# A change to a kernel

A Trainium2 kernel in raw Bass. Each change is traced through the code before it is run; then its result is given, and at the end why.

## The inputs

From the reference program:

~~~python
kernel_name = 'mk_flamingo_gated_d2_seqx_r8_2ea24b'
~~~

The reference program's inputs, by name, type and shape:

~~~text
x: float32 [32, 56, 128]
ctx_768: float32 [32, 1500, 96]
g_xattn: float32 [2]
g_ffn: float32 [2]
L0_xattn_ln1_g: float32 [128]
L0_xattn_ln1_b: float32 [128]
L0_xattn_ln2_g: float32 [96]
L0_xattn_ln2_b: float32 [96]
L0_xattn_Wq: float32 [128, 128]
L0_xattn_bq: float32 [128]
L0_xattn_Wk: float32 [96, 128]
L0_xattn_bk: float32 [128]
L0_xattn_Wv: float32 [96, 128]
L0_xattn_bv: float32 [128]
L0_xattn_Wo: float32 [128, 128]
L0_xattn_bo: float32 [128]
L0_ffn_k0: bool [256, 512]
L0_ffn_k1: bool [512, 512]
L0_ffn_k2: bool [512, 128]
L0_ffn_s0: float32 []
L0_ffn_s1: float32 []
L0_ffn_s2: float32 []
L1_xattn_Wq: float32 [128, 1024]
L1_xattn_Wk: float32 [96, 1024]
L1_xattn_Wv: float32 [96, 1024]
L1_xattn_Wo: float32 [1024, 128]
L1_xattn_bo: float32 [128]
L1_ffn_gate_kernel: float32 [128, 16]
L1_ffn_gate_bias: float32 [16]
L1_ffn_w_gate: float32 [16, 128, 64]
L1_ffn_w_up: float32 [16, 128, 64]
L1_ffn_w_down: float32 [16, 64, 128]
L1_ffn_sw_gate: float32 [128, 128]
L1_ffn_sw_up: float32 [128, 128]
L1_ffn_sw_down: float32 [128, 128]
~~~

## The kernel

This version passes the check below. Parts that the changes do not touch are left out, as marked.

~~~python
import concourse.bass as bass
from concourse import mybir
from contextlib import ExitStack
def flamingo_two_layer_kernel(nc, a, out):
    fp32, bf16, fp16, u8 = mybir.dt.float32, mybir.dt.bfloat16, mybir.dt.float16, mybir.dt.uint8
    ALU = mybir.AluOpType
    ACT = mybir.ActivationFunctionType
    AX = mybir.AxisListType
    NB, S, D = a["x"].shape
    NK, C = a["ctx_768"].shape[1:]
    C1 = C + 1
    TOK = NB * S
    G = 4
    GT = TOK // G
    GB = NB // G
    J = 12
    DJ = 8
    KP = NK // J
    H, DH = 16, 64
    HH = H // 2
    HQ = HH * S
    E0 = a["L0_xattn_Wq"].shape[1]
    MT = 112
    NT = GT // MT
    KC = NK // 3
    FF = a["L0_ffn_k1"].shape[0]
    FT = FF // 128
    NE = a["L1_ffn_w_gate"].shape[0]
    ME = a["L1_ffn_w_gate"].shape[2]
    NP = NE // 2
    EPS = 1e-05
    NREC = 7
    NPART = 3
    NGATE = 29
    STORE_AT = 2
    NU = NE // 2 + 1
    FILL_AT = (4, 5, 11, 12)
    FILL_EVAC = (7, 8, 14, 15)
    LEAD = 3
    ROW_AT = 8
    AHEAD = 7
    REDUCE_AT = AHEAD + 1
    ORDER = [NP] + list(range(NP))
    UN = 2 * J
    NATW = C1 + 1
    ctx = ExitStack()
    with ctx:
        def sb(name, shape, dt=fp32):
            return ctx.enter_context(nc.sbuf_tensor(name, shape, dt))
        def sem(name):
            return ctx.enter_context(nc.semaphore(name))
        def wait(eng, s, value):
            if not isinstance(value, int) or value > 0:
                eng.wait_ge(s, value)
        ps = ctx.enter_context(nc.psum_tensor("ps", [128, 8, 512], fp32))
        def bank16(n, dt):
            return ps[:, n, :].bitcast(dt)
        AU = sb("AU", [128, NB, 2, HQ])
        AUhi = AU[:, :, :, :].bitcast(bf16)
        AUlo = AU[:, :, :, :].bitcast(fp16)
        AUflat = AU[:, :, :, :].rearrange("p b h q -> p (b h q)")
        xT = sb("xT", [128, TOK])
        rstd = sb("rstd", [MT, G, NT])
        xn = sb("xn", [128, TOK])
        work = sb("work", [128, 2 * J * C + 4 * (J * NATW // 2) + 4 * (J * 128 // 2) + 4 * HQ + 4 * (HQ // 2)])
        def carver(flat, at):
            pos = [at]
            def carve(words, dt=fp32, rows=128):
                v = flat[0:rows, pos[0]:pos[0] + words]
                pos[0] += words
                return v if dt == fp32 else v.bitcast(dt)
            return carve
# ... lines 73 to 78 left out
        P = [carve(HQ, rows=KP) for _ in range(4)]
# ... lines 80 to 97 left out
        SLOT = 2 * HQ
# ... lines 99 to 111 left out
        U0 = carve(TOK, rows=C + NPART)
# ... lines 113 to 119 left out
        xh = carve(TOK // 2, bf16)
        xl = carve(TOK // 2, fp16)
# ... lines 122 to 161 left out
        recip = xn[:, TOK - NB * 2 * HQ // 128:TOK]
        mx = sb("mx", [MT, NT, 3])
        mneg = sb("mneg", [MT, NT], bf16)
        mx0 = sb("mx0", [S, 3])
        mneg0 = sb("mneg0", [128, 1], bf16)
        names = """x_in w_in row_in w1_in w2_in const prep_pe prep_ev prep_misc gates
            ln_mean ln_xc ln_sq ln_var ln_ve ln_rs ln_bc ln_xn
            x1 q0 qT a0 a0hi a0lo
            stA smA rsA shA x2 x2s natA_hi natA_lo fillA fevA maxA redA negA mtA rowA qkA expA ploA pvA uA
            sumB invB sumD invD recB bcB unB oB oTB yB ybB xB xh xl h1 r1 hlo1 h2 r2 hlo2 h3 xB2 aq ahi alo zrow
            natC_hi natC_lo fillC fevC maxC redC negC mtC rowC qkC expC ploC pvC uC
            sel recD bcD unD yh ydD xD score lg ge gate cT cTs gt up th zg zu cw moe dn fin tr ev out_done""".split()
        s = {n: sem("s_" + n) for n in names}
        s_rawA = [sem(f"s_rawA{n}") for n in range(4)]
        s_rawC = [sem(f"s_rawC{n}") for n in range(2)]
        ctx_v = a["ctx_768"].rearrange("b (p j) c -> b p (j c)", j=J)
        cvec = lambda n: a[n].rearrange("(p a) -> p a", a=1)
        rvec = lambda n: a[n].rearrange("(a p) -> a p", a=1)
        loads = [
# ... lines 181 to 207 left out
        def cols_of(g):
            return slice(g * GT, g * GT + GT) if isinstance(g, int) else bass.ds(g * GT, GT)
        def later(b, n):
            return not isinstance(b, int) or b + n < NB
        def stage_a_items(eng, body):
            for b in range(4):
                body(b, b)
            with eng.Fori(1, NB // 4 - 1) as i:
                for k in range(4):
                    body(4 * i + k, k)
            for b in range(NB - 4, NB):
                body(b, b % 4)
        def parts_of(width):
            return xn[:, 0:NPART * width].rearrange("p (n k) -> p n k", n=NPART)
        def truncated(v):
            return v.bitcast(bf16)[:, 1::2]
        block = ctx.enter_context(nc.Block())
        @block.sync
        def _(eng):
            for n, (dst, src) in enumerate(loads):
                eng.dma_start(dst, src).then_inc(s["w_in"] if n else s["x_in"], 16)
            for dst, src in loads3:
                eng.dma_start(dst, src).then_inc(s["w2_in"], 16)
            def load_a(b, k):
                wait(eng, s["natA_lo"], b - 3)
                eng.dma_start(raw[k], ctx_v[b]).then_inc(s_rawA[k], 16)
            for b in range(4):
                load_a(b, b)
            with eng.Fori(1, NB // 4) as i:
                for k in range(4):
                    load_a(4 * i + k, k)
            def rows_of(t, n):
                return t[C + n:C + n + 1, :].rearrange("a (p k) -> a p k", p=128)
            eng.wait_ge(s["uA"], NB)
            eng.dma_start(recip[:, 0:TOK // 128], rows_of(U0, 0)).then_inc(s["sumB"], 16)
            eng.wait_ge(s["recB"], NREC)
            for n in range(NPART):
                eng.dma_start(rows_of(U0, n), parts_of(TOK // 128)[:, n, :]).then_inc(s["invB"], 16)
            def load_c(b, k):
                wait(eng, s["natC_lo"], b - 1)
                eng.dma_start(raw[k], ctx_v[b]).then_inc(s_rawC[k], 16)
            eng.wait_ge(s["natA_lo"], NB)
            load_c(0, 0)
            load_c(1, 1)
            with eng.Fori(1, NB // 2) as i:
                for k in range(2):
                    load_c(2 * i + k, k)
            eng.wait_ge(s["uC"], 2 * NB)
            eng.dma_start(recip[:, :], rows_of(AUflat, 0)).then_inc(s["sumD"], 16)
            eng.wait_ge(s["recD"], NREC)
            for n in range(NPART):
                eng.dma_start(rows_of(AUflat, n), parts_of(2 * NB * HQ // 128)[:, n, :]).then_inc(s["invD"], 16)
            out_v = out.rearrange("b s d -> (b s) d").rearrange("(g t p) d -> g p t d", t=NT, p=MT)
            with eng.Fori(0, G) as g:
                eng.wait_ge(s["ev"], g + 1)
                eng.dma_start(out_v[g], ost).then_inc(s["out_done"], 16)
            eng.wait_ge(s["out_done"], 16 * G)
        @block.gpsimd
        def _(eng):
            n = 0
            for t, v in ((ones, 1.0), (mean_w, 1.0 / D), (nhalf, -0.5)):
# ... lines 269 to 281 left out
            eng.memset(mneg0[:, :], 0.0).then_inc(s["const"], 1)
            eng.memset(A0_hi[:, TOK:TOK + 128], 0.0).then_inc(s["const"], 1)
            n += 1 + 1 + 12 + 2
            eng.wait_ge(s["const"], n)
# ... lines 286 to 293 left out
            def layer_norms(k):
                for g in range(G):
                    eng.wait_ge(s["ln_ve"], G * k + g + 1)
                    eng.tensor_tensor(rstd[:, g, :], rstd[:, g, :], nhalf[0:MT, :].to_broadcast([MT, NT]), ALU.pow)\
                       .then_inc(s["ln_rs"], 1)
            layer_norms(0)
            layer_norms(1)
            def rstd_a(b, k):
                eng.wait_ge(s["smA"], 7 * b + 7)
                v = sm[k % 2][:, 4, :]
                eng.tensor_tensor(v, v, nhalf[0:KP, :].to_broadcast([KP, J]), ALU.pow).then_inc(s["rsA"], 1)
            def low_part(b, k, hi, lo):
                src = raw[k].rearrange("p (j c) -> p j c", j=J)
                eng.wait_ge(hi, b + 1)
                eng.tensor_tensor(nat_lo[k][:, :, 0:C], src, nat_hi[k][:, :, 0:C], ALU.subtract)\
                   .then_inc(lo, 1)
            def low_a(b, k):
                low_part(b, k, s["natA_hi"], s["natA_lo"])
            def body_a(b, k):
                if later(b, 2):
                    low_a(b + 2, (k + 2) % 4)
                if later(b, 4):
                    rstd_a(b + 4, k)
            rstd_a(0, 0)
            rstd_a(1, 1)
            low_a(0, 0)
            rstd_a(2, 2)
            low_a(1, 1)
            rstd_a(3, 3)
            stage_a_items(eng, body_a)
            layer_norms(2)
            layer_norms(3)
            eng.wait_ge(s["ln_xn"], 4 * G)
            for g in range(G):
                eng.memset(AU[C:C1, g * GB:g * GB + GB, :, :].rearrange("p b h q -> p (b h q)"), 0.0)\
                   .then_inc(s["zrow"], 1)
            eng.wait_ge(s["zrow"], G)
            low_part(0, 0, s["natC_hi"], s["natC_lo"])
            low_part(1, 1, s["natC_hi"], s["natC_lo"])
            with eng.Fori(1, NB // 2) as i:
                for k in range(2):
                    low_part(2 * i + k, k, s["natC_hi"], s["natC_lo"])
            eng.wait_ge(s["pvC"], UN * NB)
            eng.memset(pairsel, 1.0).then_inc(s["sel"], 1)
            eng.wait_ge(s["sel"], 1)
            eng.affine_select(out=pairsel, in_=pairsel, compare_op=ALU.is_ge, fill=0.0,
                              base=0, pattern=[[-NPART, NE], [0, ME]], channel_multiplier=1)\
               .then_inc(s["sel"], 1)
# ... lines 342 to 348 left out
        def _(eng):
# ... lines 350 to 355 left out
            def layer_norms(k):
                for g in range(G):
                    eng.wait_ge(s["ln_xc"], G * k + g + 1)
                    eng.activation(sqv[:, cols_of(g)], xc[:, cols_of(g)], ACT.Square).then_inc(s["ln_sq"], 1)
# ... lines 360 to 365 left out
            for g in range(G):
                eng.wait_ge(s["a0"], g + 1)
                eng.activation(A0_hi[0:C1, cols_of(g)], ps[0:C1, g, 0:GT], ACT.Copy).then_inc(s["a0hi"], 1)
            def fill_evac(src_bank, q, k, sig):
                T, dt = (T_hi, bf16) if q < 2 else (T_lo, fp16)
                src = bank16(src_bank, dt)[0:C1, 0:6 * 128].rearrange("p (j k) -> p j k", j=6)
                eng.activation(T[k][0:C1, 6 * (q % 2):6 * (q % 2) + 6, 0:KP], src[:, :, 0:KP], ACT.Copy)\
                   .then_inc(sig, 1)
            def high_part(k, sig):
                eng.activation(nat_hi[k][:, :, 0:C], raw[k].rearrange("p (j c) -> p j c", j=J), ACT.Copy)\
                   .then_inc(sig, 1)
            def fill_a(b, k, quarters):
                for q in quarters:
                    eng.wait_ge(s["fillA"], 4 * b + q + 1)
                    fill_evac((4, 7)[q % 2], q, k % 2, s["fevA"])
            def normalise(b, k):
                eng.wait_ge(s["shA"], b + 1)
                v, src = sm[k % 2], raw[k].rearrange("p (j c) -> p j c", j=J)
                for j in range(DJ, J):
                    ins = eng.activation(src[:, j, :], src[:, j, :], ACT.Identity, bias=v[:, 5, j:j + 1],
                                         scale=v[:, 4, j:j + 1])
                ins.then_inc(s["x2s"], 1)
            def high_a(b, k):
                eng.wait_ge(s["x2"], b + 1)
                eng.wait_ge(s["x2s"], b + 1)
                high_part(k, s["natA_hi"])
            def body_a(b, k):
                for u in range(2):
                    eng.wait_ge(s["qkA"], 2 * b + u + 1)
                    wait(eng, s["pvA"], b - 1)
                    slot = 2 * (k % 2) + u
                    eng.activation(P[slot][:, 0:6 * S], ps[0:KP, u, 0:6 * S], ACT.Exp).then_inc(s["expA"], 1)
# ... lines 398 to 402 left out
                eng.wait_ge(s["pvA"], b + 1)
                eng.activation(U0[0:C1, bass.ds(b * S, S)], ps[0:C1, 3, 0:S], ACT.Copy).then_inc(s["uA"], 1)
                if later(b, 2):
                    fill_a(b + 2, (k + 2) % 4, (0, 1))
            normalise(0, 0)
            high_a(0, 0)
            normalise(1, 1)
            high_a(1, 1)
            fill_a(0, 0, (0, 1, 2, 3))
            fill_a(1, 1, (0, 1))
            stage_a_items(eng, body_a)
            for g in range(G):
                eng.wait_ge(s["oB"], g + 1)
                eng.activation(qT[:, cols_of(g)], ps[:, 4 + g, 0:GT], ACT.Identity, bias=bvA[:, :])\
                   .then_inc(s["oTB"], 1)
            for g in range(G):
                eng.wait_ge(s["yB"], g + 1)
                eng.activation(yb[:, cols_of(g)], ps[:, g, 0:GT], ACT.Identity, bias=bo0).then_inc(s["ybB"], 1)
            layer_norms(2)
            for g in range(G):
                eng.wait_ge(s["ln_xn"], 2 * G + g + 1)
                eng.activation(xh[:, cols_of(g)], xn[:, cols_of(g)], ACT.Copy).then_inc(s["xh"], 1)
            def relus(g, bank, tiles, done, sig, scale):
                for m in range(FT):
                    eng.wait_ge(done, FT * g + m + 1)
                    eng.activation(tiles[:, m, :], ps[:, bank + m, 0:GT], ACT.Relu, scale=scale).then_inc(sig, 1)
            relus(0, 0, hf[0], s["h1"], s["r1"], sx[:, 0:1])
            for g in range(G):
                if g >= 2:
                    eng.wait_ge(s["h3"], g - 1)
                relus(g, 4, hf[2 + g % 2], s["h2"], s["r2"], sx[:, 1:2])
                if g + 1 < G:
                    relus(g + 1, 0, hf[(g + 1) % 2], s["h1"], s["r1"], sx[:, 0:1])
            layer_norms(3)
            with eng.Fori(0, G) as g:
                for h in range(H):
                    eng.wait_ge(s["aq"], H * g + h + 1)
                    dst = AUhi[0:C, bass.ds(g * GB, GB), h // HH, (h % HH) * S:(h % HH) * S + S]
                    eng.activation(dst, ps[0:C, h % 8, 0:GT].rearrange("p (b q) -> p b q", b=GB), ACT.Copy)\
                       .then_inc(s["ahi"], 1)
            def u_evac(b, h):
                eng.wait_ge(s["pvC"], UN * b + J * (h + 1))
                eng.activation(AU[0:C1, b, h, :], ps[0:C1, 3 + h, 0:HQ], ACT.Copy).then_inc(s["uC"], 1)
            def high_c(b, k):
                eng.wait_ge(s_rawC[k], 16 * (b // 2) + 16 if isinstance(b, int) else b * 8 + (16 - 8 * k))
                wait(eng, s["pvC"], UN * (b - 1))
                high_part(k, s["natC_hi"])
            def body_c(b, k, first, last):
                for u in range(UN):
                    slot = u % 4
                    eng.wait_ge(s["qkC"], UN * b + u + 1)
                    wait(eng, s["pvC"], UN * b + u - 3)
                    eng.activation(P[slot][:, :], ps[0:KP, u % 3, 0:HQ], ACT.Exp).then_inc(s["expC"], 1)
                    if u == LEAD and not first:
                        u_evac(b - 1, 1)
                        if not last:
                            high_c(b + 1, 1 - k)
                    if u == J + LEAD:
                        u_evac(b, 0)
                    if u in FILL_EVAC and not last:
                        q = FILL_EVAC.index(u)
                        eng.wait_ge(s["fillC"], 4 * (b + 1) + q + 1)
                        fill_evac(7, q, 1 - k, s["fevC"])
            high_c(0, 0)
            high_c(1, 1)
            for q in range(4):
                eng.wait_ge(s["fillC"], q + 1)
                fill_evac(7, q, 0, s["fevC"])
            body_c(0, 0, True, False)
            with eng.Fori(0, NB // 2 - 1) as i:
                body_c(2 * i + 1, 1, False, False)
                body_c(2 * i + 2, 0, False, False)
            body_c(NB - 1, 1, False, True)
            u_evac(NB - 1, 1)
            with eng.Fori(0, G) as g:
                eng.wait_ge(s["yh"], H * g + H)
                eng.activation(ydm, ps[:, 4, 0:GT], ACT.Identity, bias=bo1).then_inc(s["ydD"], 1)
# ... lines 480 to 482 left out
            def store(g):
                eng.wait_ge(s["tr"], g + 1)
                eng.activation(ost, ps[0:MT, 6, :].rearrange("p (t d) -> p t d", t=NT), ACT.Copy)\
                   .then_inc(s["ev"], 1)
            def experts(g, first):
                for i in range(NU):
                    eng.wait_ge(s["gt"], NU * g + max(i, 1) + 1)
                    eng.activation(tnh[i % 2], ps[:, 3 * (i % 2), 0:GT], ACT.Tanh, scale=0.5)\
                       .then_inc(s["th"], 1)
                    if i == 1:
                        eng.wait_ge(s["cT"], g + 1)
                        eng.activation(combT, bank16(6, bf16)[0:NPART * NE, 0:GT], ACT.Copy).then_inc(s["cTs"], 1)
                    if i == STORE_AT + 1 and not first:
                        store(g - 1)
                if not first:
                    eng.wait_ge(s["out_done"], 16 * g)
# ... lines 499 to 503 left out
        def _(eng):
            ev = [0]
            def take():
                eng.wait_ge(s["prep_pe"], ev[0] + 1)
                ev[0] += 1
                return ps[:, ev[0] % 2, :]
# ... lines 510 to 545 left out
            def layer_norms(k, src, src_ready=None):
                for g in range(G):
                    eng.wait_ge(s["ln_mean"], G * k + g + 1)
                    eng.tensor_tensor(xc[:, cols_of(g)], src[:, cols_of(g)], ps[:, g, 0:GT], ALU.subtract)\
                       .then_inc(s["ln_xc"], 1)
                for g in range(G):
                    eng.wait_ge(s["ln_var"], G * k + g + 1)
                    eng.tensor_scalar(rstd[:, g, :], ps[0:MT, 4 + g, 0:NT], EPS, None, ALU.add)\
                       .then_inc(s["ln_ve"], 1)
                for g in range(G):
                    eng.wait_ge(s["ln_bc"], G * k + g + 1)
                    eng.tensor_tensor(xn[:, cols_of(g)], xc[:, cols_of(g)], ps[:, g, 0:GT], ALU.mult)\
                       .then_inc(s["ln_xn"], 1)
# ... lines 559 to 590 left out
            def normalise(b, k):
                eng.wait_ge(s["rsA"], b + 1)
                v, src = sm[k % 2], raw[k].rearrange("p (j c) -> p j c", j=J)
                eng.scalar_tensor_tensor(v[:, 5, :], v[:, 0, :], -1.0, v[:, 4, :], ALU.mult, ALU.mult)\
                   .then_inc(s["shA"], 1)
                for j in range(DJ):
                    ins = eng.tensor_scalar(src[:, j, :], src[:, j, :], v[:, 0, j:j + 1], v[:, 4, j:j + 1],
                                            ALU.subtract, ALU.mult)
                ins.then_inc(s["x2"], 1)
            def maxima_a(b):
                for c in range(3):
                    eng.wait_ge(s["maxA"], 3 * b + c + 1)
                    eng.tensor_reduce(mx0[:, c:c + 1], ps[0:S, 5 + c % 2, 0:KC], AX.X, ALU.max)\
                       .then_inc(s["redA"], 1)
                eng.wait_ge(s["redA"], 3 * b + 3)
                wait(eng, s["mtA"], b)
                eng.tensor_reduce(mneg0[0:S, :], mx0[:, :], AX.X, ALU.max, negate=True).then_inc(s["negA"], 1)
            def row_a(b):
                eng.wait_ge(s["mtA"], b + 1)
                row = A0_hi[C:C1, bass.ds(b * S, S)]
                eng.tensor_tensor(row, bank16(2, bf16)[0:1, 0:S], row, ALU.add).then_inc(s["rowA"], 1)
            def body_a(b, k):
# ... lines 613 to 615 left out
                for u in range(2):
                    slot = 2 * (k % 2) + u
                    eng.wait_ge(s["expA"], 2 * b + u + 1)
                    eng.tensor_tensor(P_lo[slot][:, 0:6 * S], P[slot][:, 0:6 * S],
                                      P[slot].bitcast(bf16)[:, 1:12 * S:2], ALU.subtract).then_inc(s["ploA"], 1)
                if later(b, 4):
                    stats(b + 4, k, range(J // 2, 3 * J // 4))
# ... lines 623 to 631 left out
            stats(1, 1, range(J))
            normalise(0, 0)
            stats(2, 2, range(J))
            normalise(1, 1)
            stats(3, 3, range(J))
            maxima_a(0)
            row_a(0)
            normalise(2, 2)
            stage_a_items(eng, body_a)
            def invert(width, ready, sig):
                r, parts = recip[:, 0:width], parts_of(width)
                eng.memset(parts, 0.0).then_inc(sig, 1)
                eng.wait_ge(ready, 16)
                eng.reciprocal(r, r).then_inc(sig, 1)
                for n in range(NPART):
                    eng.wait_ge(sig, 2 + 2 * n)
                    eng.tensor_copy(truncated(parts[:, n, :]), r).then_inc(sig, 1)
                    if n + 1 < NPART:
                        eng.wait_ge(sig, 3 + 2 * n)
                        eng.tensor_tensor(r, r, parts[:, n, :], ALU.subtract).then_inc(sig, 1)
            invert(TOK // 128, s["sumB"], s["recB"])
            for g in range(G):
                eng.wait_ge(s["bcB"], g + 1)
                eng.tensor_tensor(xc[0:C, cols_of(g)], U0[0:C, cols_of(g)], ps[0:C, g, 0:GT], ALU.mult)\
                   .then_inc(s["unB"], 1)
            for g in range(G):
                eng.wait_ge(s["ybB"], g + 1)
                eng.scalar_tensor_tensor(xT[:, cols_of(g)], yb[:, cols_of(g)], sc[:, 0:1], xT[:, cols_of(g)],
                                         ALU.mult, ALU.add).then_inc(s["xB"], 1)
            eng.wait_ge(s["xB"], G)
            layer_norms(2, xT)
            for g in range(G):
                eng.wait_ge(s["xh"], g + 1)
                eng.tensor_tensor(xl[:, cols_of(g)], xn[:, cols_of(g)], xh[:, cols_of(g)], ALU.subtract)\
                   .then_inc(s["xl"], 1)
            def low_parts(g, at, ready, sig):
                for m in range(FT):
                    eng.wait_ge(ready, FT * g + m + 1)
                    eng.tensor_tensor(hlo[at][:, m, :], hf[at][:, m, :], hf[at][:, m, :].bitcast(bf16)[:, 1:2 * GT:2],
                                      ALU.subtract).then_inc(sig, 1)
            low_parts(0, 0, s["r1"], s["hlo1"])
            for g in range(G):
                low_parts(g, 2 + g % 2, s["r2"], s["hlo2"])
                if g + 1 < G:
                    low_parts(g + 1, (g + 1) % 2, s["r1"], s["hlo1"])
                eng.wait_ge(s["h3"], g + 1)
                eng.scalar_tensor_tensor(xT[:, cols_of(g)], ps[:, 0, 0:GT], sx[:, 2:3], xT[:, cols_of(g)],
                                         ALU.mult, ALU.add).then_inc(s["xB2"], 1)
            eng.wait_ge(s["xB2"], G)
            layer_norms(3, xT)
            with eng.Fori(0, G) as g:
                for h in range(H):
                    eng.wait_ge(s["ahi"], H * g + h + 1)
                    at = (h % HH) * S
                    bs = bass.ds(g * GB, GB)
                    eng.tensor_tensor(AUlo[0:C, bs, h // HH, HQ + at:HQ + at + S],
                                      ps[0:C, h % 8, 0:GT].rearrange("p (b q) -> p b q", b=GB),
                                      AUhi[0:C, bs, h // HH, at:at + S], ALU.subtract).then_inc(s["alo"], 1)
            def maximum(b, n):
                t, c = n // 3 % NT, n % 3
                if n % J == 0:
                    wait(eng, s["negC"], 2 * b + n // J)
                eng.wait_ge(s["maxC"], UN * b + n + 1)
                eng.tensor_reduce(mx[:, t, c:c + 1], ps[0:MT, 5 + n % 2, 0:KC], AX.X, ALU.max)\
                   .then_inc(s["redC"], 1)
                if n % J == J - 1:
                    g = 2 * b + n // J
                    eng.wait_ge(s["redC"], UN * b + n + 1)
                    wait(eng, s["mtC"], g)
                    eng.tensor_reduce(mneg[:, :], mx[:, :, :], AX.X, ALU.max, negate=True).then_inc(s["negC"], 1)
            def row_c(b, h):
                eng.wait_ge(s["mtC"], 2 * b + h + 1)
                eng.tensor_copy(AUhi[C:C1, b, h, 0:HQ], bank16(7, bf16)[0:1, 0:HQ]).then_inc(s["rowC"], 1)
            def body_c(b, k, last):
                for u in range(UN):
                    slot = u % 4
                    eng.wait_ge(s["expC"], UN * b + u + 1)
                    eng.tensor_tensor(P_lo[slot][:, :], P[slot][:, :], P[slot].bitcast(bf16)[:, 1:2 * HQ:2],
                                      ALU.subtract).then_inc(s["ploC"], 1)
                    if u == ROW_AT:
                        row_c(b, 1)
                    if u == ROW_AT + J and not last:
                        row_c(b + 1, 0)
                    if u < REDUCE_AT:
                        maximum(b, UN - REDUCE_AT + u)
                    elif not last:
                        maximum(b + 1, u - REDUCE_AT)
            eng.wait_ge(s["zrow"], G)
            for n in range(UN - REDUCE_AT):
                maximum(0, n)
                if n == J - 1:
                    row_c(0, 0)
            body_c(0, 0, False)
# ... lines 725 to 728 left out
            def residual(g):
                eng.wait_ge(s["ydD"], g + 1)
                eng.scalar_tensor_tensor(xT[:, cols_of(g)], ydm, sc[:, 1:2], xT[:, cols_of(g)], ALU.mult, ALU.add)\
                   .then_inc(s["xD"], 1)
            def head_values(g, first):
                bs = bass.ds(g * GB, GB)
                for h in range(H):
                    at = (h % HH) * S
                    n = H * g + h
                    eng.wait_ge(s["bcD"], n + 1)
                    if h >= 4 or not first:
                        eng.wait_ge(s["yh"], n - 3)
                    eng.tensor_tensor(un[h % 4][0:C, :].rearrange("p (b q) -> p b q", b=GB),
                                      AU[0:C, bs, h // HH, at:at + S],
                                      ps[0:C, h % 4, 0:GT].rearrange("p (b q) -> p b q", b=GB), ALU.mult)\
                       .then_inc(s["unD"], 1)
                    if h == 2 and not first:
                        residual(g - 1)
            invert(2 * NB * HQ // 128, s["sumD"], s["recD"])
            head_values(0, True)
            with eng.Fori(1, G) as g:
                head_values(g, False)
            residual(G - 1)
            eng.wait_ge(s["xD"], G)
            layer_norms(4, xT)
            eng.wait_ge(s["ge"], 1)
            eng.tensor_scalar(gw["e1"], gw["e1"], 1.0, None, ALU.add).then_inc(s["score"], 1)
            eng.wait_ge(s["score"], 1)
            eng.reciprocal(gw["sc"], gw["e1"]).then_inc(s["score"], 1)
            eng.wait_ge(s["score"], 2)
            eng.tensor_tensor(gw["sfc"].rearrange("p (t e) -> p t e", e=NE),
# ... lines 760 to 763 left out
            def routing(g, step):
# ... lines 765 to 768 left out
                n = [(0, 5, 7, 12, 14, 16, 18, 20, 24)[step]]
                def done(ins):
                    n[0] += 1
                    ins.then_inc(s["gate"], 1)
                    eng.wait_ge(s["gate"], n0 + n[0])
                def pairs(v, k, m):
                    v = v.rearrange("p (k m) -> p k m", k=k)
                    sh = [MT, k, m, m]
                    gt, eq = (gw[x][:, 0:k * m * m].rearrange("p (k e j) -> p k e j", k=k, e=m) for x in ("gt", "eq"))
                    return v.unsqueeze(2).to_broadcast(sh), v.unsqueeze(3).to_broadcast(sh), gt, eq
                def compare(v, k, m):
                    other, own, gt, eq = pairs(v, k, m)
                    done(eng.tensor_tensor(gt, other, own, ALU.is_gt))
                    done(eng.tensor_tensor(eq, other, own, ALU.is_equal))
                def combine(v, k, m):
                    _, _, gt, eq = pairs(v, k, m)
                    low = lower[:, 0:m, 0:m].unsqueeze(1).to_broadcast([MT, k, m, m])
                    done(eng.tensor_tensor(eq, eq, low, ALU.mult))
                    done(eng.tensor_tensor(gt, gt, eq, ALU.add))
                def count(v, rank, k, m):
                    done(eng.tensor_reduce(rank.rearrange("p (k m) -> p k m", k=k), pairs(v, k, m)[2], AX.X, ALU.add))
# ... lines 790 to 857 left out
        def _(eng):
# ... lines 859 to 861 left out
            def give():
                n[0] += 1
                wait(eng, s["prep_ev"], n[0] - 2)
                return ps[:, n[0] % 2, :]
# ... lines 866 to 899 left out
            def layer_norms(k, src, ready, count):
                for g in range(G):
                    wait(eng, ready, count + g)
                    eng.matmul(ps[:, g, 0:GT], mean_w[:, :], src[:, cols_of(g)], start=True, stop=True)\
                       .then_inc(s["ln_mean"], 1)
                for g in range(G):
                    eng.wait_ge(s["ln_sq"], G * k + g + 1)
                    for t in range(NT):
                        at = GT * g + MT * t
                        mm = eng.matmul(ps[0:MT, 4 + g, t:t + 1], sqv[:, at:at + MT], mean_w[:, 0:1],
                                        start=True, stop=True)
                    mm.then_inc(s["ln_var"], 1)
                for g in range(G):
                    eng.wait_ge(s["ln_rs"], G * k + g + 1)
                    for t in range(NT):
                        mm = eng.matmul(ps[:, g, MT * t:MT * t + MT], rstd[:, g, t:t + 1].to_broadcast([MT, 128]),
                                        idf[0:MT, 0:MT], start=True, stop=True)
                    mm.then_inc(s["ln_bc"], 1)
# ... lines 918 to 927 left out
            def fill(dst_bank, q, k, sig):
                src, ident, dt = (nat_hi[k], idb, bf16) if q < 2 else (nat_lo[k], idh, fp16)
                dst = bank16(dst_bank, dt)
                for i in range(6):
                    mm = eng.transpose(dst[0:C1, 128 * i:128 * i + KP], src[:, 6 * (q % 2) + i, 0:C1],
                                       ident[0:KP, 0:KP])
                mm.then_inc(sig, 1)
            def scores(dst, T, j, hi, lo, sig):
                eng.matmul(dst, T_hi[T][0:C1, j, :], hi, start=True, stop=False)
                eng.matmul(dst, T_lo[T][0:C1, j, :], hi, start=False, stop=False)
                mm = eng.matmul(dst, T_hi[T][0:C1, j, :], lo, start=False, stop=True)
                if sig is not None:
                    mm.then_inc(sig, 1)
            def values(dst, k, j, slot, c0, width, sig):
                hi = P[slot].bitcast(bf16)[:, 2 * c0 + 1:2 * (c0 + width):2]
                eng.matmul(dst, nat_hi[k][:, j, 0:C1], hi, start=(j == 0), stop=False)
                eng.matmul(dst, nat_lo[k][:, j, 0:C1], hi, start=False, stop=False)
                mm = eng.matmul(dst, nat_hi[k][:, j, 0:C1], P_lo[slot][:, c0:c0 + width], start=False,
                                stop=(j == J - 1))
                if sig is not None:
                    mm.then_inc(sig, 1)
            def fill_a(b, k, quarters):
                for q in quarters:
                    eng.wait_ge(s["natA_hi" if q < 2 else "natA_lo"], b + 1)
                    wait(eng, s["fevA"], 4 * b + q - 1)
                    fill((4, 7)[q % 2], q, k, s["fillA"])
            def maximum_a(b, k, c):
                eng.wait_ge(s["fevA"], 4 * b + (1 if c == 0 else 2))
                wait(eng, s["redA"], 3 * b + max(c - 1, 0))
                eng.matmul(ps[:, 5 + c % 2, 0:KC], A0_hi[0:C1, bass.ds(b * S, 128)],
                           T_hi[k % 2][0:C1, 4 * c:4 * c + 4, 0:KP], start=True, stop=True).then_inc(s["maxA"], 1)
            def shift_a(b):
                eng.wait_ge(s["negA"], b + 1)
                wait(eng, s["rowA"], b)
                eng.transpose(bank16(2, bf16)[0:1, 0:128], mneg0[:, :], idb[:, :]).then_inc(s["mtA"], 1)
            def scores_a(b, k, u):
                wait(eng, s["expA"], 2 * b + u - 1)
                for i in range(6):
                    cs = bass.ds(b * S, S)
                    scores(ps[:, u, S * i:S * i + S], k % 2, 6 * u + i, A0_hi[0:C1, cs], A0_lo[0:C1, cs],
                           s["qkA"] if i == 5 else None)
            def values_a(b, k, u):
                if u == 0:
                    wait(eng, s["uA"], b)
                eng.wait_ge(s["ploA"], 2 * b + u + 1)
                for i in range(6):
                    values(ps[0:C1, 3, 0:S], k, 6 * u + i, 2 * (k % 2) + u, S * i, S,
                           s["pvA"] if 6 * u + i == J - 1 else None)
# ... lines 976 to 992 left out
                    fill_a(b + 2, (k + 2) % 4, (0, 1))
            eng.wait_ge(s["a0lo"], G)
            fill_a(0, 0, (0, 1))
            for c in range(3):
                maximum_a(0, 0, c)
            shift_a(0)
            fill_a(0, 0, (2, 3))
            fill_a(1, 1, (0, 1))
            stage_a_items(eng, body_a)
            eng.wait_ge(s["invB"], 16 * NPART)
            for g in range(G):
                eng.matmul(ps[0:C, g, 0:GT], spread[:, :], truncated(U0[:, cols_of(g)]), start=True, stop=True)\
                   .then_inc(s["bcB"], 1)
            for g in range(G):
                eng.wait_ge(s["unB"], g + 1)
                eng.matmul(ps[:, 4 + g, 0:GT], wvA[:, :], xc[0:C, cols_of(g)], start=True, stop=True)\
                   .then_inc(s["oB"], 1)
            for g in range(G):
                eng.wait_ge(s["oTB"], g + 1)
                eng.matmul(ps[:, g, 0:GT], wo0[:, :], qT[:, cols_of(g)], start=True, stop=True).then_inc(s["yB"], 1)
            layer_norms(2, xT, s["xB"], 1)
            def first(g):
                eng.wait_ge(s["xl"], G if g == 0 else g + 1)
                if g >= 2:
                    eng.wait_ge(s["xB2"], g - 1)
                for m in range(FT):
                    w = w0[:, 128 * m:128 * m + 128]
                    eng.matmul(ps[:, m, 0:GT], w, xh[:, cols_of(g)], start=True, stop=False)
                    eng.matmul(ps[:, m, 0:GT], w, xl[:, cols_of(g)], start=False, stop=True).then_inc(s["h1"], 1)
            def second(g):
                x, lo = hf[g % 2], hlo[g % 2]
                for m in range(FT):
                    for k in range(FT):
                        if m == 0:
                            eng.wait_ge(s["hlo1"], FT * g + k + 1)
                        w = w1[:, k, 128 * m:128 * m + 128]
                        eng.matmul(ps[:, 4 + m, 0:GT], w, x[:, k, :].bitcast(bf16)[:, 1:2 * GT:2],
                                   start=(k == 0), stop=False)
                        mm = eng.matmul(ps[:, 4 + m, 0:GT], w, lo[:, k, :], start=False, stop=(k == FT - 1))
                    mm.then_inc(s["h2"], 1)
            def third(g):
                x, lo = hf[2 + g % 2], hlo[2 + g % 2]
                if g + 1 < G:
                    eng.wait_ge(s["r1"], FT * (g + 1) + 1)
                else:
                    eng.wait_ge(s["xB2"], G - 1)
                for k in range(FT):
                    eng.wait_ge(s["hlo2"], FT * g + k + 1)
                    eng.matmul(ps[:, 0, 0:GT], w2[:, k, :], x[:, k, :].bitcast(bf16)[:, 1:2 * GT:2],
                               start=(k == 0), stop=False)
                    mm = eng.matmul(ps[:, 0, 0:GT], w2[:, k, :], lo[:, k, :], start=False, stop=(k == FT - 1))
                mm.then_inc(s["h3"], 1)
            first(0)
            for g in range(G):
# ... lines 1047 to 1049 left out
                third(g)
            eng.wait_ge(s["xB2"], G)
            layer_norms(3, xT, s["xB2"], 1)
            eng.wait_ge(s["ln_xn"], 4 * G)
            def layer1_queries(g):
                for h in range(H):
                    if h >= 8 or not isinstance(g, int):
                        eng.wait_ge(s["alo"], H * g + h - 7)
                    eng.matmul(ps[0:C, h % 8, 0:GT], Mh[:, h, :], xn[:, cols_of(g)], start=True, stop=True)\
                       .then_inc(s["aq"], 1)
            layer1_queries(0)
            with eng.Fori(1, G) as g:
                layer1_queries(g)
            def fill_c(b, q, k):
                if q % 2 == 0:
                    eng.wait_ge(s["natC_hi" if q == 0 else "natC_lo"], b + 1)
                wait(eng, s["fevC"], 4 * b + q)
                fill(7, q, k, s["fillC"])
            def maximum(b, k, n):
                h, t, c = n // J, n // 3 % NT, n % 3
                if n == 0:
                    eng.wait_ge(s["fevC"], 4 * b + 2)
                wait(eng, s["redC"], UN * b + n - 1)
                eng.matmul(ps[0:MT, 5 + n % 2, 0:KC], AUhi[0:C, b, h, MT * t:MT * t + MT],
                           T_hi[k][0:C, 4 * c:4 * c + 4, 0:KP], start=True, stop=True).then_inc(s["maxC"], 1)
            def shift_c(b, h, filled):
                g = 2 * b + h
                eng.wait_ge(s["negC"], g + 1)
                eng.wait_ge(s["fevC"], filled)
                for t in range(NT):
                    mm = eng.transpose(bank16(7, bf16)[0:1, MT * t:MT * t + MT], mneg[:, t:t + 1],
                                       idb[0:MT, 0:MT])
                mm.then_inc(s["mtC"], 1)
            def qk(b, k, u):
                h, j = u // J, u % J
                if j == 0:
                    eng.wait_ge(s["rowC"], 2 * b + h + 1)
                    eng.wait_ge(s["fevC"], 4 * b + 4)
                wait(eng, s["expC"], UN * b + u - 2)
                scores(ps[:, u % 3, 0:HQ], k, j, AUhi[0:C1, b, h, 0:HQ], AUlo[0:C1, b, h, HQ:2 * HQ], s["qkC"])
            def body_c(b, k, last):
                for u in range(UN):
                    h, j = u // J, u % J
                    if u + LEAD < UN:
                        qk(b, k, u + LEAD)
                    elif not last:
                        qk(b + 1, 1 - k, u + LEAD - UN)
                    if u < AHEAD:
                        maximum(b, k, UN - AHEAD + u)
                    elif not last:
                        maximum(b + 1, 1 - k, u - AHEAD)
                    if j == 0:
                        wait(eng, s["uC"], 2 * b + h - 1)
                    eng.wait_ge(s["ploC"], UN * b + u + 1)
                    values(ps[0:C1, 3 + h, 0:HQ], k, j, u % 4, 0, HQ, s["pvC"])
                    if u in FILL_AT and not last:
                        fill_c(b + 1, FILL_AT.index(u), 1 - k)
                    if u == ROW_AT - 1:
                        shift_c(b, 1, 4 * b + (4 if last else 6))
                    if u == ROW_AT + J - 1 and not last:
                        shift_c(b + 1, 0, 4 * b + 8)
            eng.wait_ge(s["alo"], H * G)
            for q in range(4):
                fill_c(0, q, 0)
            for n in range(UN - AHEAD):
                maximum(0, 0, n)
                if n == J - 1:
                    shift_c(0, 0, 4)
            for u in range(LEAD):
                qk(0, 0, u)
            body_c(0, 0, False)
            with eng.Fori(0, NB // 2 - 1) as i:
                body_c(2 * i + 1, 1, False)
                body_c(2 * i + 2, 0, False)
            body_c(NB - 1, 1, True)
            eng.wait_ge(s["invD"], 16 * NPART)
            eng.wait_ge(s["sel"], 3)
            def spread_row(g, h):
                n = H * g + h
                if h >= 4 or not isinstance(g, int) or g > 0:
                    eng.wait_ge(s["unD"], n - 3)
                at = (h % HH) * S
                part = AUhi[0:C + NPART, bass.ds(g * GB, GB), h // HH, 2 * at + 1:2 * (at + S):2]
                eng.matmul(ps[0:C, h % 4, 0:GT], spread[:, :], part, start=True, stop=True).then_inc(s["bcD"], 1)
            def heads(g, first, last):
                for h in range(H):
                    if h + 2 < H:
                        spread_row(g, h + 2)
                    elif not last:
                        spread_row(g + 1, h + 2 - H)
                    if h == 0 and not first:
                        eng.wait_ge(s["ydD"], g)
                    eng.wait_ge(s["unD"], H * g + h + 1)
                    eng.matmul(ps[:, 4, 0:GT], Nh[:, h, :], un[h % 4][0:C, :], start=(h == 0), stop=(h == H - 1))\
                       .then_inc(s["yh"], 1)
            spread_row(0, 0)
            spread_row(0, 1)
            heads(0, True, False)
            with eng.Fori(1, G - 1) as g:
                heads(g, False, False)
            heads(G - 1, False, True)
            layer_norms(4, xT, s["xD"], 1)
            eng.wait_ge(s["ln_xn"], 5 * G)
            eng.wait_ge(s["w2_in"], 16 * len(loads3))
            for g in range(G):
                for t in range(NT):
                    at = GT * g + MT * t
                    mm = eng.matmul(ps[0:MT, 6, NE * (NT * g + t):NE * (NT * g + t) + NE], xn[:, at:at + MT], gk[:, :],
# ... lines 1158 to 1174 left out
            def weights(i):
                eng.matmul(ps[:, 3 * (i % 2) + 2, 0:GT], pairsel[:, 128 * ORDER[i]:128 * ORDER[i] + 128], combT,
                           start=True, stop=True).then_inc(s["cw"], 1)
            def turn_result(g):
                eng.wait_ge(s["fin"], g + 1)
                for t in range(NT):
                    mm = eng.transpose(ps[0:MT, 6, 128 * t:128 * t + 128], fo[:, MT * t:MT * t + MT], idf[:, :])
                mm.then_inc(s["tr"], 1)
            def experts(g, first, last):
                eng.wait_ge(s["gate"], NGATE * (g + 1))
                if first:
# ... lines 1186 to 1218 left out
_INS = ['x', 'ctx_768', 'g_xattn', 'g_ffn', 'L0_xattn_ln1_g', 'L0_xattn_ln1_b', 'L0_xattn_ln2_g',
# ... lines 1220 to 1224 left out
_SHAPE = (32, 56, 128)
def kernel(**inputs):
# ... lines 1227 to 1232 left out
    for name in _INS:
# ... lines 1234 to 1237 left out
        args[name] = nc.dram_tensor(f"in_{name}_dram", v.shape, _mybir.dt.from_np(v.dtype),
                                    kind="ExternalInput").ap()
    out = nc.dram_tensor("out_0_dram", _SHAPE, _mybir.dt.float32, kind="ExternalOutput").ap()
# ... lines 1241 to 1244 left out
~~~

## The check

Each version is built for the chip and then run in the instruction-level simulator with its race detector on. The run must end, and the outputs must be finite and agree with the reference within bounds. A version can fail by a data race, a semaphore race, a deadlock, NaN or inf, wrong values, a read of memory that it has not written, or a refusal by the build. The simulator fills memory that was never written with NaN and refuses most reads of bytes that still belong to an earlier tile.

## Change 1, to the kernel above

~~~diff
--- before.py
+++ after.py
@@ -168,7 +168,7 @@
             ln_mean ln_xc ln_sq ln_var ln_ve ln_rs ln_bc ln_xn
             x1 q0 qT a0 a0hi a0lo
             stA smA rsA shA x2 x2s natA_hi natA_lo fillA fevA maxA redA negA mtA rowA qkA expA ploA pvA uA
-            sumB invB sumD invD recB bcB unB oB oTB yB ybB xB xh xl h1 r1 hlo1 h2 r2 hlo2 h3 xB2 aq ahi alo zrow
+            sumB invB sumD invD sumE invE recE recB bcB unB oB oTB yB ybB xB xh xl h1 r1 hlo1 h2 r2 hlo2 h3 xB2 aq ahi alo zrow
             natC_hi natC_lo fillC fevC maxC redC negC mtC rowC qkC expC ploC pvC uC
             sel recD bcD unD yh ydD xD score lg ge gate cT cTs gt up th zg zu cw moe dn fin tr ev out_done""".split()
         s = {n: sem("s_" + n) for n in names}
@@ -217,8 +217,9 @@
                     body(4 * i + k, k)
             for b in range(NB - 4, NB):
                 body(b, b % 4)
-        def parts_of(width):
-            return xn[:, 0:NPART * width].rearrange("p (n k) -> p n k", n=NPART)
+        SPAN_B, SPAN_D, SPAN_E = (0, TOK // 128), (0, 3 * GB * SLOT // 128), (3 * GB * SLOT // 128, NB * SLOT // 128)
+        def parts_of(span):
+            return xn[:, NPART * span[0]:NPART * span[1]].rearrange("p (n k) -> p n k", n=NPART)
         def truncated(v):
             return v.bitcast(bf16)[:, 1::2]
         block = ctx.enter_context(nc.Block())
@@ -236,27 +237,32 @@
             with eng.Fori(1, NB // 4) as i:
                 for k in range(4):
                     load_a(4 * i + k, k)
-            def rows_of(t, n):
-                return t[C + n:C + n + 1, :].rearrange("a (p k) -> a p k", p=128)
+            def rows_of(t, span, n):
+                return t[C + n:C + n + 1, 128 * span[0]:128 * span[1]].rearrange("a (p k) -> a p k", p=128)
+            def sums_out(t, span, sig):
+                eng.dma_start(recip[:, span[0]:span[1]], rows_of(t, span, 0)).then_inc(sig, 16)
+            def parts_back(t, span, inverted, sig):
+                eng.wait_ge(inverted, NREC)
+                for n in range(NPART):
+                    eng.dma_start(rows_of(t, span, n), parts_of(span)[:, n, :]).then_inc(sig, 16)
             eng.wait_ge(s["uA"], NB)
-            eng.dma_start(recip[:, 0:TOK // 128], rows_of(U0, 0)).then_inc(s["sumB"], 16)
-            eng.wait_ge(s["recB"], NREC)
-            for n in range(NPART):
-                eng.dma_start(rows_of(U0, n), parts_of(TOK // 128)[:, n, :]).then_inc(s["invB"], 16)
+            sums_out(U0, SPAN_B, s["sumB"])
             def load_c(b, k):
                 wait(eng, s["natC_lo"], b - 1)
                 eng.dma_start(raw[k], ctx_v[b]).then_inc(s_rawC[k], 16)
             eng.wait_ge(s["natA_lo"], NB)
             load_c(0, 0)
             load_c(1, 1)
+            parts_back(U0, SPAN_B, s["recB"], s["invB"])
             with eng.Fori(1, NB // 2) as i:
                 for k in range(2):
                     load_c(2 * i + k, k)
+            eng.wait_ge(s["uC"], 2 * 3 * GB)
+            sums_out(AUflat, SPAN_D, s["sumD"])
+            parts_back(AUflat, SPAN_D, s["recD"], s["invD"])
             eng.wait_ge(s["uC"], 2 * NB)
-            eng.dma_start(recip[:, :], rows_of(AUflat, 0)).then_inc(s["sumD"], 16)
-            eng.wait_ge(s["recD"], NREC)
-            for n in range(NPART):
-                eng.dma_start(rows_of(AUflat, n), parts_of(2 * NB * HQ // 128)[:, n, :]).then_inc(s["invD"], 16)
+            sums_out(AUflat, SPAN_E, s["sumE"])
+            parts_back(AUflat, SPAN_E, s["recE"], s["invE"])
             out_v = out.rearrange("b s d -> (b s) d").rearrange("(g t p) d -> g p t d", t=NT, p=MT)
             with eng.Fori(0, G) as g:
                 eng.wait_ge(s["ev"], g + 1)
@@ -321,6 +327,8 @@
             low_a(1, 1)
             rstd_a(3, 3)
             stage_a_items(eng, body_a)
+            low_part(0, 0, s["natC_hi"], s["natC_lo"])
+            low_part(1, 1, s["natC_hi"], s["natC_lo"])
             layer_norms(2)
             layer_norms(3)
             eng.wait_ge(s["ln_xn"], 4 * G)
@@ -328,8 +336,6 @@
                 eng.memset(AU[C:C1, g * GB:g * GB + GB, :, :].rearrange("p b h q -> p (b h q)"), 0.0)\
                    .then_inc(s["zrow"], 1)
             eng.wait_ge(s["zrow"], G)
-            low_part(0, 0, s["natC_hi"], s["natC_lo"])
-            low_part(1, 1, s["natC_hi"], s["natC_lo"])
             with eng.Fori(1, NB // 2) as i:
                 for k in range(2):
                     low_part(2 * i + k, k, s["natC_hi"], s["natC_lo"])
@@ -411,6 +417,15 @@
             fill_a(0, 0, (0, 1, 2, 3))
             fill_a(1, 1, (0, 1))
             stage_a_items(eng, body_a)
+            def high_c(b, k):
+                eng.wait_ge(s_rawC[k], 16 * (b // 2) + 16 if isinstance(b, int) else b * 8 + (16 - 8 * k))
+                wait(eng, s["pvC"], UN * (b - 1))
+                high_part(k, s["natC_hi"])
+            high_c(0, 0)
+            high_c(1, 1)
+            for q in range(4):
+                eng.wait_ge(s["fillC"], q + 1)
+                fill_evac(7, q, 0, s["fevC"])
             for g in range(G):
                 eng.wait_ge(s["oB"], g + 1)
                 eng.activation(qT[:, cols_of(g)], ps[:, 4 + g, 0:GT], ACT.Identity, bias=bvA[:, :])\
@@ -443,10 +458,6 @@
             def u_evac(b, h):
                 eng.wait_ge(s["pvC"], UN * b + J * (h + 1))
                 eng.activation(AU[0:C1, b, h, :], ps[0:C1, 3 + h, 0:HQ], ACT.Copy).then_inc(s["uC"], 1)
-            def high_c(b, k):
-                eng.wait_ge(s_rawC[k], 16 * (b // 2) + 16 if isinstance(b, int) else b * 8 + (16 - 8 * k))
-                wait(eng, s["pvC"], UN * (b - 1))
-                high_part(k, s["natC_hi"])
             def body_c(b, k, first, last):
                 for u in range(UN):
                     slot = u % 4
@@ -463,11 +474,6 @@
                         q = FILL_EVAC.index(u)
                         eng.wait_ge(s["fillC"], 4 * (b + 1) + q + 1)
                         fill_evac(7, q, 1 - k, s["fevC"])
-            high_c(0, 0)
-            high_c(1, 1)
-            for q in range(4):
-                eng.wait_ge(s["fillC"], q + 1)
-                fill_evac(7, q, 0, s["fevC"])
             body_c(0, 0, True, False)
             with eng.Fori(0, NB // 2 - 1) as i:
                 body_c(2 * i + 1, 1, False, False)
@@ -638,18 +644,22 @@
             row_a(0)
             normalise(2, 2)
             stage_a_items(eng, body_a)
-            def invert(width, ready, sig):
-                r, parts = recip[:, 0:width], parts_of(width)
-                eng.memset(parts, 0.0).then_inc(sig, 1)
-                eng.wait_ge(ready, 16)
-                eng.reciprocal(r, r).then_inc(sig, 1)
-                for n in range(NPART):
-                    eng.wait_ge(sig, 2 + 2 * n)
-                    eng.tensor_copy(truncated(parts[:, n, :]), r).then_inc(sig, 1)
-                    if n + 1 < NPART:
-                        eng.wait_ge(sig, 3 + 2 * n)
-                        eng.tensor_tensor(r, r, parts[:, n, :], ALU.subtract).then_inc(sig, 1)
-            invert(TOK // 128, s["sumB"], s["recB"])
+            def invert(span, ready, sig, steps=range(NREC)):
+                v, parts = recip[:, span[0]:span[1]], parts_of(span)
+                for n in steps:
+                    if n == 0:
+                        ins = eng.memset(parts, 0.0)
+                    elif n == 1:
+                        eng.wait_ge(ready, 16)
+                        ins = eng.reciprocal(v, v)
+                    else:
+                        eng.wait_ge(sig, n)
+                        if n % 2 == 0:
+                            ins = eng.tensor_copy(truncated(parts[:, n // 2 - 1, :]), v)
+                        else:
+                            ins = eng.tensor_tensor(v, v, parts[:, n // 2 - 1, :], ALU.subtract)
+                    ins.then_inc(sig, 1)
+            invert(SPAN_B, s["sumB"], s["recB"])
             for g in range(G):
                 eng.wait_ge(s["bcB"], g + 1)
                 eng.tensor_tensor(xc[0:C, cols_of(g)], U0[0:C, cols_of(g)], ps[0:C, g, 0:GT], ALU.mult)\
@@ -712,6 +722,8 @@
                         row_c(b, 1)
                     if u == ROW_AT + J and not last:
                         row_c(b + 1, 0)
+                    if last and u - REDUCE_AT in range(NREC):
+                        invert(SPAN_D, s["sumD"], s["recD"], (u - REDUCE_AT,))
                     if u < REDUCE_AT:
                         maximum(b, UN - REDUCE_AT + u)
                     elif not last:
@@ -744,7 +756,8 @@
                        .then_inc(s["unD"], 1)
                     if h == 2 and not first:
                         residual(g - 1)
-            invert(2 * NB * HQ // 128, s["sumD"], s["recD"])
+                    if h == 4 and first:
+                        invert(SPAN_E, s["sumE"], s["recE"])
             head_values(0, True)
             with eng.Fori(1, G) as g:
                 head_values(g, False)
@@ -999,6 +1012,14 @@
             fill_a(0, 0, (2, 3))
             fill_a(1, 1, (0, 1))
             stage_a_items(eng, body_a)
+            def fill_c(b, q, k):
+                if q % 2 == 0:
+                    eng.wait_ge(s["natC_hi" if q == 0 else "natC_lo"], b + 1)
+                wait(eng, s["fevC"], 4 * b + q)
+                fill(7, q, k, s["fillC"])
+            for q in range(4):
+                fill_c(0, q, 0)
+            eng.wait_ge(s["fevC"], 4)
             eng.wait_ge(s["invB"], 16 * NPART)
             for g in range(G):
                 eng.matmul(ps[0:C, g, 0:GT], spread[:, :], truncated(U0[:, cols_of(g)]), start=True, stop=True)\
@@ -1060,11 +1081,6 @@
             layer1_queries(0)
             with eng.Fori(1, G) as g:
                 layer1_queries(g)
-            def fill_c(b, q, k):
-                if q % 2 == 0:
-                    eng.wait_ge(s["natC_hi" if q == 0 else "natC_lo"], b + 1)
-                wait(eng, s["fevC"], 4 * b + q)
-                fill(7, q, k, s["fillC"])
             def maximum(b, k, n):
                 h, t, c = n // J, n // 3 % NT, n % 3
                 if n == 0:
@@ -1109,8 +1125,6 @@
                     if u == ROW_AT + J - 1 and not last:
                         shift_c(b + 1, 0, 4 * b + 8)
             eng.wait_ge(s["alo"], H * G)
-            for q in range(4):
-                fill_c(0, q, 0)
             for n in range(UN - AHEAD):
                 maximum(0, 0, n)
                 if n == J - 1:
@@ -1145,6 +1159,7 @@
             spread_row(0, 0)
             spread_row(0, 1)
             heads(0, True, False)
+            eng.wait_ge(s["invE"], 16 * NPART)
             with eng.Fori(1, G - 1) as g:
                 heads(g, False, False)
             heads(G - 1, False, True)
~~~

### Trace

1. The hunks, in order.
- Names: sumE, invE and recE are added. The printed name list then holds 118 entries, plus six raw semaphores, below the 256 on the core, of which some are reserved.
- `parts_of` takes a span. With NB=32, S=56, TOK=1792, HQ=448, SLOT=896, GB=8: SPAN_B=(0,14), SPAN_D=(0,168), SPAN_E=(168,224).
- Sync: the B parts go back after the first two C loads. The D sums split into batches 0-23 (uC≥48) and 24-31 (uC≥64).
- GpSimd: `low_part(0)` and `low_part(1)` move before `layer_norms(2)`.
- ScalarE: `high_c(0)`, `high_c(1)` and four evacuations of bank 7 move to just after stage A.
- VectorE: `invert` becomes steppable. The D steps run inside the last `body_c`, the E steps at h==4 of `head_values(0)`.
- PE: `fill_c(0, ...)` moves ahead of the invB wait, with a wait on fevC≥4. A wait on invE follows `heads(0)`.

2. Span arithmetic. `recip` is xn[:,1568:1792], 224 words. D takes recip[0:168] and parts xn[0:504]; E takes recip[168:224], which is xn[1736:1792], and parts xn[504:672]. Nothing overlaps. AUflat is 32*2*448=28672 wide; D covers columns 0:21504, which is 24*896, exactly batches 0-23; E covers 21504:28672. The rearranges give k=168 and k=56, matching both sides. B gives 14 words from 1792/128.

3. The steps of `invert`. Step 0 is the memset and step 1 waits `ready` and takes the reciprocal. Steps 2,4,6 copy parts 0,1,2 and steps 3,5 subtract parts 0,1. Step n waits sig≥n, so each sees its predecessor complete: n=2 needs memset and reciprocal, n=6 needs five steps plus the memset. The total is 7=NREC. In the last body, u=8..14 gives n=0..6. The old waits 2,3,4,5,6 are reproduced.

4. Do the early C loads or fills clash with stage A? Sync issues `load_c(0,0)` after uA≥32 and natA_lo≥32, so the last low parts have read raw. ScalarE's `high_c(0,0)` follows its last uA copy, which waited pvA≥32, so the PE has finished reading nat_hi and T. GpSimd's low part waits natC_hi and inherits that. Bank 7 was evacuated by ScalarE's earlier fevA copies, and the first fill waits natC_hi≥1 from that same FIFO. Carve offsets are in left-out lines, so aliasing of nat, T and raw with stage B tiles cannot be judged.

5. Bank 7 against stage B: `oB` for g=3 writes bank 4+3=7. `eng.wait_ge(s["fevC"], 4)` precedes it, so all four evacuations are complete. That closes it.

6. Is there a cycle around stage B? ScalarE waits s_rawC, which sync issues before it waits recB. VectorE's recB needs sumB, issued earlier. PE's fills need natC_hi, natC_lo and fevC; GpSimd's moved low parts need only natC_hi. None of these waits on the PE's stage B work. The later load of b=2 waits natC_lo≥1, by which time raw[0] has been read by both engines. No cycle.

7. Is there a cycle at the end? sumD needs uC≥48; the 48th copy is u_evac(23,1), in body 24 at u=3. The last load (b=31) waits natC_lo≥30, before body 31. VectorE reaches its sumD wait in body 31 at u=9, so this is met without body 31 finishing. recE is produced at h==4, needing sumE, hence uC=64, hence only stage C finishing. PE waits invE after `heads(0)`, whose unD values come from VectorE after that point. It ends.

8. Does `heads(0)` touch E columns? Its spread rows reach g=0 and then (1,0),(1,1): batches 0-15, inside D. g=3 is first reached in `heads(2)`, after the invE wait. Closed for AU.

9. The old invD wait also carried uC≥64 to the PE, because sync waited `2 * NB` before producing it. Now sync waits only for uC≥48 before producing invD. Which PSUM reads relied on that? After body 31 the unfinished ScalarE reads may be u_evac(31,0) on bank 3 and u_evac(31,1) on bank 4 (`ps[0:C1, 3 + h, 0:HQ]`).
Banks 0-2: PE's last `values` waited ploC=768, so every Exp is complete. Bank 3: u_evac(31,0) is issued at u=15, before Exp u=16..23; the ScalarE queue is strict FIFO by the Trainium skill's PSUM page, and PE waited on those Exps. Bank 3 is covered through that queue.

10. Bank 4. `u_evac(NB - 1, 1)` comes after the whole of body 31 and waits pvC≥24*31+24=768, the PE's very last values matmul. PE then waits invD (48) and sel≥3, and issues spread_row(0,0), (0,1), (0,2). At h=0 it waits unD≥1 and issues `eng.matmul(ps[:, 4, 0:GT], Nh[:, 0, :], ...)` with start=True, overwriting bank 4.
Does any of those waits include the 64th uC? invD: sync waits uC≥48, then recD, whose steps are in VectorE's body 31; no. sel: GpSimd waits pvC≥768 and makes pairsel; it never waits on ScalarE's copy. unD≥1: VectorE waits bcD≥1 and had waited expC up to 768; the copy is issued after that last Exp. The first VectorE wait that includes uC=64 is sumE at h==4, after unD 1..5 have been issued. Left-out original lines 725-728 have room only for the Fori, its two bodies and the last body.
The PE's own last uC wait is at b=31, j=0, h=1: 2*31+1-1=62, so neither of batch 31's copies is covered.

11. Hence ScalarE's read of bank 4, partitions 0:C1, columns 0:448, and the PE's write of bank 4, columns 0:448, have only pvC as a common ancestor. The same bytes are overwritten and the same bank and quadrants are touched. The Trainium skill's PSUM page says a PE write against a ScalarE read there collides and must be guarded by a semaphore. The GpSimd selection and the VectorE multiply probably give the copy time to finish, but time is not order.

12. Weighing. Spans, steps, fills and termination hold on the printed lines. The uncovered access is heads(0), h=0 into bank 4 against u_evac(31,1). The old `uC` ≥ 64 behind invD ordered it, and moving that wait to the E part leaves no replacement before h==4. A finite result may well follow by timing, but a detector that follows semaphore order should report this pair. The forecast is a data race; the remaining doubt is the aliasing in left-out carve lines.

Verdict before the run: it fails with a data race (chance of passing: 14 in 100).

### Result

The version failed with a data race.

~~~text
PsumBankConflict: PSUM bank conflict (core 0): PE WRITE(ps) and the earlier Activation READ(ps) both use PSUM bank 4, partitions 0-31, and nothing orders them: the earlier instruction is Activation instruction #1522 and engine PE is only synchronized with Activation instructions through #1521.
Prior Instruction I-1637 : ACT Activation wait:S[s_pvC]>=768 out=[dt.float32@AU_set+28224:[[28672, 97], [1, 448]]] in=[dt.float32@ps_set+2048:[[4096, 97], [1, 448]], 0, 1, 0] func=ActivationFunctionType.Copy  update:S[s_uC]++1
Current Instruction I-8200 :  PE Matmult wait:S[s_unD]>=1 out=[dt.float32@ps_set+2048:[[4096, 128], [1, 448]]] in=[dt.float32@work_set:[[10416, 96], [1, 448]], dt.float32@Nh_set:[[2048, 96], [1, 128]]] start_tensor_calc=True stop_tensor_calc=False tile_size=(128, 128) tile_position=(0, 0)  update:S[s_yh]++1
~~~

## Trying a fix

Steps 9 to 11 found this: I-1637 is `u_evac(NB - 1, 1)`, Activation #1522 reading bank 4; I-8200 is the h=0 matmul of `heads(0, True, False)`, ordered only through #1521. PE needs `uC` at 2 * 32 = 64 before that write; waiting there leaves the first spread rows and D split early.

~~~diff
--- before.py
+++ after.py
@@ -1159,4 +1159,5 @@
             spread_row(0, 0)
             spread_row(0, 1)
+            eng.wait_ge(s["uC"], 2 * NB)
             heads(0, True, False)
             eng.wait_ge(s["invE"], 16 * NPART)
~~~

The 64th `uC` increment comes from the named Activation read itself, so every later PE write to bank 4, and the bank 3 write at h=1, follows both copies of batch 31. That copy waits only for `pvC` at 768, which PE has already issued, so no cycle arises. The E columns are first read in `heads(2)`, behind `invE`, and `layer_norms(4)` follows it too. What remains is a later overlap hidden in the left-out carve lines, which seems unlikely. Chance of passing: 88 in 100.

The patched version passed the check.

The run confirms that the bank 4 conflict is gone and that the check reports nothing behind it; the patched version was not run on a chip. The patch cures the fault with the missing order itself. The wait also holds back `spread_row(0, 2)`, which writes bank 2 and did not need it. `spread_row(0, 0)` and `spread_row(0, 1)` still go ahead, and the D and E split stays. The other hunks passed together; no run tested one alone.

## Why change 1 failed

The deciding rule, from the Trainium skill's PSUM page, is that accesses of two engines to one PSUM bank and quadrant need an order between them. Before the change sync's `eng.wait_ge(s["uC"], 2 * NB)` stood in front of the sums whose inversion leads to `invD`, so PE's `invD` wait carried the last copy. On a chip nothing would hold PE back either: an overlap raises PSUM_COLLISION, and a late copy would read overwritten sums.

The trace in hindsight. The forecast before the run was right, and step 10 decided it: none of PE's waits before the first bank 4 matmul includes `uC` at 64. Step 9's cover for bank 3 is consistent with the message. Step 1 has a false count: the changed name list holds 112 entries, and 118 is the total with the six raw semaphores; its conclusion, below the 256 on the core, of which some are reserved, stands. Step 7 says that the `unD` values of `heads(0)` come after the E inversion; those of heads 0 to 4 are issued before it, as step 10 has it. It also says that `recE` needs only stage C to finish; VectorE reaches that inversion only after `bcD` at 5 and `yh` at 1, which PE gives inside `heads(0)`. PE waits for `invE` only after `heads(0)`, so there is still no cycle. The aliasing doubt of step 4 rested on left-out carve lines; the patched version passes with the early fills unchanged, which settles it for the simulator only. Step 10's remark on left-out lines 725-728 was an inference, and the message is consistent with it.

To carry over. When a DMA's wait on an evacuation count is split so that part of the data goes earlier, list every PSUM bank whose reuse was ordered through the old full count, and check that each first overwrite is still ordered after that bank's last evacuation, by a wait on it or through a chain such as the one that covered bank 3.
